# A change to a kernel

A Trainium2 kernel in raw Bass. Each change is traced through the code before it is run; then its result is given, and at the end why.

## The inputs

From the reference program:

~~~python
kernel_name = 'mk_metaformer_d1_conv_nhwc512_r4_4f874f'
~~~

The reference program's inputs, by name, type and shape:

~~~text
x: float32 [8, 16, 16, 128]
L0_conv_w_qkv: float32 [128, 384]
L0_conv_q_gamma: float32 [16]
L0_conv_q_beta: float32 [16]
L0_conv_k_gamma: float32 [16]
L0_conv_k_beta: float32 [16]
L0_ffn_gate_w: float32 [8, 128]
L0_ffn_gate_b: float32 [8]
L0_ffn_w1: float32 [8, 128, 512]
L0_ffn_b1: float32 [8, 512]
L0_ffn_w2: float32 [8, 512, 128]
L0_ffn_b2: float32 [8, 128]
~~~

## The kernel

This version passes the check below. Parts that the changes do not touch are left out, as marked.

~~~python
from contextlib import ExitStack
import numpy as np
import concourse.bass as bass
from concourse import mybir
F32 = mybir.dt.float32
F16 = mybir.dt.float16
BF16 = mybir.dt.bfloat16
I32 = mybir.dt.int32
U16 = mybir.dt.uint16
U32 = mybir.dt.uint32
ALU = mybir.AluOpType
ACT = mybir.ActivationFunctionType
AX = mybir.AxisListType.X
P = 128
HEADS, DH = 8, 16
TOPK = 2
CAP_FACTOR = 1.2
LN_C_EPS, LN_H_EPS, LN_T_EPS = 1e-6, 1e-5, 1e-5
UPPER_DIGITS = (3, 3, 4, 4)
LOWER_DIGITS = (3, 3, 3, 3, 4)
def build(nc, x, w_qkv, q_gamma, q_beta, k_gamma, k_beta, gate_w, gate_b, w1, b1, w2, b2, out):
    B, L, W, C = x.shape
    N = L * W
    T = B * N
    E, _, HID = w1.shape
    NT = T // P
    TPB = N // P
    HC = HID // P
    CAP = int(CAP_FACTOR * T / E)
    CHUNKS = [(c * P, min(P, CAP - c * P)) for c in range(-(-CAP // P))]
    NC = len(CHUNKS)
    LAST, HALF = NC - 1, P // 2
    assert CHUNKS[LAST][1] <= HALF and E % 2 == 0
    TE = NT * E
    ROW = C + E
    MAJ = 16
    SUB = P // MAJ
    CM = NC * SUB
    ROUNDS = [(half, sum(ds[i + 1:]), d) for half, ds in enumerate((UPPER_DIGITS, LOWER_DIGITS)) for i, d in enumerate(ds)]
    NR = len(ROUNDS)
    CAND = 2 ** max(d for _, _, d in ROUNDS) - 1
    CUTS = (0, 3 * NT // 8, 3 * NT // 4, NT)
    GATHERS_AFTER = (13, 1, 2, 1, 1, 2,)
    X_PARTS = [(0, 1), (1, 2), (2, B // 2), (B // 2, B)]
    def part_of(b):
        return next(n for n, (_, end) in enumerate(X_PARTS) if b < end)
    assert C == P and TE == P and HEADS * DH == C
    x_d = x.rearrange("b l w c -> (b l w) c").rearrange("(t p) c -> p t c", p=P)
    out_rows = out.rearrange("b l w c -> (b l w) c")
    out_d = out_rows.rearrange("(t p) c -> p t c", p=P)
    table = nc.dram_tensor("table", [T, ROW], F32, kind="Internal").ap()
    table_d = table.rearrange("(t p) c -> p t c", p=P)
    with ExitStack() as ctx:
        def sb(name, shape, dt=F32):
            return ctx.enter_context(nc.sbuf_tensor(name, shape, dt))
        def sem(name):
            return ctx.enter_context(nc.semaphore(name))
        x_sb = sb("x_sb", [P, NT, C])
        wqkv = sb("wqkv", [C, 3 * C])
        vecs = sb("vecs", [P, 4, DH])
        gate_rows = sb("gate_rows", [E, C])
        gate_bias = sb("gate_bias", [P, E])
        b1_rows = sb("b1_rows", [E * HC, P])
# ... lines 64 to 85 left out
        w_c = sb("w_c", [C, 3 * C])
        w_sum = sb("w_sum", [C, 2 * HEADS])
        q_rows = sb("q_rows", [1, 2, HEADS, DH])
        q_cols = sb("q_cols", [P, 2])
        kbeta_rows = sb("kbeta_rows", [P, HEADS, DH])
        stat = sb("stat", [P, NT, 6])
        mv = sb("mv", [P, NT, 2])
# ... lines 93 to 96 left out
        q_work = sb("q_work", [P, 2, T])
        qT, qsqT = q_work[:, 0, :], q_work[:, 1, :]
        kv = sb("kv", [P, NT, 2 * C])
        ksq = sb("ksq", [P, NT, C])
        kss = sb("kss", [P, NT, HEADS])
        kq_var = sb("kq_var", [P, NT, 2, HEADS])
        kq_std = sb("kq_std", [P, NT, 2, HEADS])
        kq_rstd = sb("kq_rstd", [P, NT, 2, HEADS])
        kn = ksq
        dots = sb("dots", [P, B, P])
# ... lines 107 to 115 left out
        shift2 = sb("shift2", [P, NT])
        gate_c = sb("gate_c", [E, C])
        gate_sum = sb("gate_sum", [E, 1])
        gateT = sb("gateT", [C, E])
        b1T = sb("b1T", [P, E * HC])
# ... lines 121 to 159 left out
        PAIR_ROWS = 2 * LAST + 1
# ... lines 161 to 166 left out
        y = q_work[:, :, :].rearrange("p a t -> p (a t)")[:, 0:E * NC * C].rearrange(
            "p (e n c) -> p e n c", e=E, n=NC)
        banks = [ctx.enter_context(nc.psum_tensor(f"bank{i}", [P, 512], F32)) for i in range(8)]
        ps_T, ps_q, ps_kv, ps_d, ps_o, ps_T1, ps_qss, misc = banks
        ps_logit = misc[:, 0:TE]
        ps_small = misc[:, 256:512]
        ps_run = banks[1][:, 0:2 * TE]
        ps_total = banks[1][:, 2 * TE:2 * TE + E]
        ps_h = [banks[1], banks[2], banks[3], banks[4]]
        ps_x = banks[0]
        ps_ys = [banks[5], banks[7]]
        ps_grid = banks[6]
        ps_cnt = banks[7]
        x_in = [sem(f"x_in{n}") for n in range(len(X_PARTS))]
        wqkv_in, vecs_in, gate_in, b_in, w1_in, w2_in = (sem(n) for n in (
            "wqkv_in", "vecs_in", "gate_in", "b_in", "w1_in", "w2_in"))
        pool_step, dve_step = sem("pool_step"), sem("dve_step")
        ident_ready, const_ready, warm_ready = sem("ident_ready"), sem("const_ready"), sem("warm_ready")
        wh_ready, wv_ready, wmean_done, wc_ready, vec_ready, gatec_ready = (
            sem("wh_ready"), sem("wv_ready"), sem("wmean_done"), sem("wc_ready"), sem("vec_ready"), sem("gatec_ready"))
        cols_T, cols_ready, eps_ready = sem("cols_T"), sem("cols_ready"), sem("eps_ready")
        small_T, small_ready, b1T_done = sem("small_T"), sem("small_ready"), sem("b1T_done")
        var_ready, std_ready, rstd_ready = sem("var_ready"), sem("std_ready"), sem("rstd_ready")
        T_done, T_copied = sem("T_done"), sem("T_copied")
        q_done, q_copied, kv_done, kv_copied = sem("q_done"), sem("q_copied"), sem("kv_done"), sem("kv_copied")
        qss_done, kqvar_ready, kqstd_ready, kqrstd_ready, kn_ready = (
            sem("qss_done"), sem("kqvar_ready"), sem("kqstd_ready"), sem("kqrstd_ready"), sem("kn_ready"))
        d_done, dots_ready, o_done, o_used, x1_ready = (
            sem("d_done"), sem("dots_ready"), sem("o_done"), sem("o_used"), sem("x1_ready"))
        var2_ready, std2_ready, shift2_ready, x2_ready = (
            sem("var2_ready"), sem("std2_ready"), sem("shift2_ready"), sem("x2_ready"))
        T1_done, T1_copied, logit_done = sem("T1_done"), sem("T1_copied"), sem("logit_done")
        shifted_ready, exp_ready, routed_ready = sem("shifted_ready"), sem("exp_ready"), sem("routed_ready")
        compared, summed, member_ready, run_done = (
            sem("compared"), sem("summed"), sem("member_ready"), sem("run_done"))
        onehot_ready, grid_done, grid_ready, index_done, index_ready = (
            sem("onehot_ready"), sem("grid_done"), sem("grid_ready"), sem("index_done"), sem("index_ready"))
        pair_gathered = [sem(f"pair_gathered{g}") for g in range(E // 2)]
        gathered = [sem(f"gathered{e}") for e in range(E)]
        xgT_done, xgT_ready, h_done, h_ready, y_done, y_ready = (
            sem("xgT_done"), sem("xgT_ready"), sem("h_done"), sem("h_ready"), sem("y_done"), sem("y_ready"))
        table_out, out_init = sem("table_out"), sem("out_init")
        added = [sem(f"added{e}") for e in range(E)]
        block = ctx.enter_context(nc.Block())
        def img(b):
            return slice(b * TPB, (b + 1) * TPB)
        def cols(b):
            return slice(b * N, (b + 1) * N)
        def xg_chunk(e, c):
            if c < LAST:
                return xg[:, e // 2, e % 2 * LAST + c, :]
            at = e % 2 * HALF
            return xg[at:at + CHUNKS[LAST][1], e // 2, 2 * LAST, :]
        STEPS = B + 5
        def live(b):
            return 0 <= b < B
        @block.sync
        def _(sp):
            for n, (b0, b1_) in enumerate(X_PARTS):
# ... lines 226 to 229 left out
                if n == 1:
                    for k, v in enumerate((q_gamma, q_beta, k_gamma, k_beta)):
                        sp.dma_start(vecs[:, k, :], v.partition_broadcast(P)).then_inc(vecs_in, 16)
                    sp.dma_start(gate_rows[:, :], gate_w).then_inc(gate_in, 16)
            sp.dma_start(gate_bias[:, :], gate_b.partition_broadcast(P)).then_inc(gate_in, 16)
            sp.dma_start(b1_rows[:, :], b1.rearrange("e (c p) -> (e c) p", p=P)).then_inc(b_in, 16)
            sp.dma_start(w1_sb[:, :, :], w1.rearrange("e c h -> c e h")).then_inc(w1_in, 16)
# ... lines 237 to 251 left out
        def _(pool):
            steps = [0]
            def link(ins):
                steps[0] += 1
                ins.then_inc(pool_step, 1)
                pool.wait_ge(pool_step, steps[0])
# ... lines 258 to 264 left out
            link(pool.memset(ones[:, :], 1.0))
            hm = head_mask[:, :].rearrange("p (h d) -> p h d", d=DH)
            link(pool.affine_select(out=hm, in_=ones[:, :].rearrange("p (h d) -> p h d", d=DH),
                                    compare_op=ALU.is_ge, fill=0.0, base=0,
                                    pattern=[[-DH, HEADS], [0, DH]], channel_multiplier=1))
            link(pool.affine_select(out=hm, in_=hm, compare_op=ALU.is_ge, fill=0.0, base=DH - 1,
                                    pattern=[[DH, HEADS], [0, DH]], channel_multiplier=-1))
            pool.tensor_scalar(head_mean[:, :], head_mask[:, :], 1.0 / N, None, ALU.mult).then_inc(const_ready, 1)
            def late_constants():
                link(pool.memset(upto[:, :], 0.0))
# ... lines 275 to 283 left out
                pool.iota(iota_cm[:, :], [[1, CM]], base=0, channel_multiplier=0, allow_small_or_imprecise_dtypes=True)
                link(pool.memset(spread[:, :, :], 0.0))
                pool.memset(tile_run[:, :, :, 0:1], 0.0)
                pool.memset(expert_run[:, :].rearrange("p (t e) -> p t e", e=E)[:, :, 0:1], 0.0)
                pool.affine_select(out=spread[:, :, :], in_=spread[:, :, :], compare_op=ALU.not_equal, fill=1.0,
                                   base=0, pattern=[[-MAJ, SUB], [1, P]], channel_multiplier=-1).then_inc(const_ready, 1)
            def scale_k(b):
                def by_head(a):
                    return a.rearrange("p t (h d) -> p t h d", d=DH)
                pool.wait_ge(kv_copied, 4 * b + 2)
                pool.wait_ge(kqrstd_ready, b + 1)
                link(pool.tensor_tensor(by_head(kn[:, img(b), :]), by_head(kv[:, img(b), 0:C]),
                                        kq_rstd[:, img(b), 0, :].unsqueeze(3).broadcast_to([P, TPB, HEADS, DH]), ALU.mult))
                pool.tensor_tensor(by_head(kn[:, img(b), :]), by_head(kn[:, img(b), :]),
                                   vecs[:, 2, :].unsqueeze(1).unsqueeze(1).broadcast_to([P, TPB, HEADS, DH]),
                                   ALU.mult).then_inc(kn_ready, 1)
            def residual(b):
                pool.wait_ge(o_used, b + 1)
                pool.tensor_tensor(x1[:, img(b), :], att[:, img(b), :], xb[:, img(b), :], ALU.add).then_inc(x1_ready, 1)
            pool.wait_ge(vecs_in, 64)
            pool.tensor_copy(q_rows[:, :, :, :], vecs[0:1, 0:2, :].unsqueeze(2).broadcast_to([1, 2, HEADS, DH]))
            pool.tensor_copy(kbeta_rows[:, :, :],
                             vecs[:, 3, :].unsqueeze(1).broadcast_to([P, HEADS, DH])).then_inc(vec_ready, 1)
            for s in range(STEPS):
                if live(s - 3):
                    residual(s - 3)
                if live(s - 1):
                    scale_k(s - 1)
            late_constants()
            def gather(e, c):
                pool.wait_ge(index_ready, e + 1)
                if c < LAST:
                    pool.indirect_dma_start(
                        out=xg_chunk(e, c), out_offset=None, in_=table,
                        in_offset=bass.IndirectOffsetOnAxis(ap=index[:, e, c:c + 1], axis=0)).then_inc(gathered[e], 16)
                else:
                    n = HALF + CHUNKS[LAST][1]
                    pool.indirect_dma_start(
                        out=xg[0:n, e // 2, 2 * LAST, :], out_offset=None, in_=table,
                        in_offset=bass.IndirectOffsetOnAxis(ap=index[0:n, e, NC:NC + 1], axis=0)
                    ).then_inc(pair_gathered[e // 2], 16)
            def scatter(e):
                if e == 0:
                    pool.wait_ge(out_init, 16 * B)
                else:
                    pool.wait_ge(added[e - 1], 16 * NC)
                for c, (_, n) in enumerate(CHUNKS):
                    pool.wait_ge(y_ready, NC * e + c + 1)
                    pool.indirect_dma_start(
                        out=out_rows, out_offset=bass.IndirectOffsetOnAxis(ap=index[0:n, e, c:c + 1], axis=0),
                        in_=y[0:n, e, c, :], in_offset=None, compute_op=ALU.add).then_inc(added[e], 16)
            pool.wait_ge(table_out, 16)
            order = []
# ... lines 337 to 341 left out
                if e >= 0:
                    scatter(e)
                n = GATHERS_AFTER[e + 1] if e + 1 < len(GATHERS_AFTER) else 0
                for next_e, c in order[done:done + n]:
                    gather(next_e, c)
                done += n
        @block.scalar
        def _(act):
            def copy_xT(b):
                act.wait_ge(T_done, b + 1)
                act.activation(xT[:, cols(b)], ps_T[:, 0:N], ACT.Copy).then_inc(T_copied, 1)
            def token_std(b):
                act.wait_ge(var_ready, b + 1)
                act.activation(std[:, img(b)], mv[:, img(b), 1], ACT.Sqrt, bias=eps[:, 0:1]).then_inc(std_ready, 1)
            act.wait_ge(eps_ready, 1)
            act.activation(sqrt_first[:, :], eps[:, 0:1], ACT.Sqrt)
            act.wait_ge(wqkv_in, 16)
            act.activation(w_h[:, 2 * C:3 * C], wqkv[:, 2 * C:3 * C], ACT.Copy).then_inc(wv_ready, 1)
            copy_xT(0)
            token_std(0)
            act.wait_ge(cols_T, 1)
            act.activation(q_cols[:, :], ps_small[:, 0:2], ACT.Copy).then_inc(cols_ready, 1)
            act.wait_ge(cols_ready, 1)
            for s in range(STEPS):
                if live(s + 1):
                    copy_xT(s + 1)
                if live(s - 1):
                    act.wait_ge(kqvar_ready, s)
                    act.activation(kq_std[:, img(s - 1), :, :], kq_var[:, img(s - 1), :, :], ACT.Sqrt,
                                   bias=zero1[:, :]).then_inc(kqstd_ready, 1)
                if live(s):
                    act.wait_ge(q_done, s + 1)
                    act.activation(qsqT[:, cols(s)], ps_q[:, 0:N], ACT.Square).then_inc(q_copied, 1)
                    act.activation(qT[:, cols(s)], ps_q[:, 0:N], ACT.Copy, scale=q_cols[:, 0:1]).then_inc(q_copied, 1)
                    src = ps_kv[:, :].rearrange("p (t c) -> p t c", t=TPB)
                    act.wait_ge(kv_done, s + 1)
                    act.activation(ksq[:, img(s), :], src[:, :, 0:C], ACT.Square).then_inc(kv_copied, 1)
                    act.activation(kv[:, img(s), 0:C], src[:, :, 0:C], ACT.Copy).then_inc(kv_copied, 1)
                    act.wait_ge(rstd_ready, s + 1)
                    for i in range(TPB):
                        t = s * TPB + i
                        act.activation(kv[:, t, C:2 * C], src[:, i, C:2 * C], ACT.Copy,
                                       scale=rstd[:, t:t + 1]).then_inc(kv_copied, 1)
                if live(s + 1):
                    token_std(s + 1)
                if live(s - 4):
                    act.wait_ge(T1_done, s - 3)
                    act.activation(x1T[:, cols(s - 4)], ps_T1[:, 0:N], ACT.Copy).then_inc(T1_copied, 1)
            act.wait_ge(var2_ready, 1)
            act.activation(std2[:, :], mv2[:, :, 1], ACT.Sqrt, bias=eps[:, 1:2]).then_inc(std2_ready, 1)
            act.wait_ge(shifted_ready, 1)
            act.activation(expd[:, :, :], shifted[:, :, :], ACT.Exp).then_inc(exp_ready, 1)
            act.wait_ge(shift2_ready, 1)
            for t in range(NT):
                act.activation(rows[:, t, 0:C], x1[:, t, :], ACT.Identity, bias=shift2[:, t:t + 1],
                               scale=rstd2[:, t:t + 1]).then_inc(x2_ready, 1)
            def tokens_in(e):
                act.wait_ge(xgT_done, e + 1)
                act.activation(xgT[:, e % 2, :], ps_x[:, 0:CAP], ACT.Copy).then_inc(xgT_ready, 1)
            act.activation(gelu_first[:, :], eps[:, 0:1], ACT.Gelu)
            tokens_in(0)
            for e in range(E):
                if e == 1:
                    tokens_in(1)
                for c in range(HC):
                    act.wait_ge(h_done, HC * e + c + 1)
                    if e >= 2 and c == 0:
                        act.wait_ge(y_done, NC * (e - 1))
                    act.activation(hid[:, e % 2, c, :], ps_h[c][:, 0:CAP], ACT.Gelu,
                                   bias=b1T[:, e * HC + c:e * HC + c + 1]).then_inc(h_ready, 1)
        @block.vector
        def _(dve):
            steps = [0]
            def link(ins):
                steps[0] += 1
                ins.then_inc(dve_step, 1)
                dve.wait_ge(dve_step, steps[0])
            def stats(b):
                dve.wait_ge(x_in[part_of(b)], 16)
                for t in range(b * TPB, (b + 1) * TPB):
                    ins = dve.bn_stats(stat[:, t, :], x_sb[:, t, :])
                link(ins)
                for t in range(b * TPB, (b + 1) * TPB):
                    ins = dve.bn_aggr(mv[:, t, :], stat[:, t, :])
                ins.then_inc(var_ready, 1)
            def stats_rest(b):
                dve.wait_ge(var_ready, b + 1)
                dve.tensor_scalar(eps_var[:, img(b)], mv[:, img(b), 1], LN_C_EPS, LN_H_EPS, ALU.add, ALU.mult)
                dve.wait_ge(std_ready, b + 1)
                dve.reciprocal(rstd[:, img(b)], std[:, img(b)]).then_inc(rstd_ready, 1)
            stats(0)
            dve.wait_ge(wqkv_in, 16)
            wv = wqkv[:, 0:2 * C].rearrange("p (h d) -> p h d", d=DH)
            link(dve.tensor_reduce(w_sum[:, :], wv, AX, ALU.add))
            dve.scalar_tensor_tensor(w_h[:, 0:2 * C].rearrange("p (h d) -> p h d", d=DH),
                                     w_sum[:, :].unsqueeze(2).broadcast_to([C, 2 * HEADS, DH]), -1.0 / DH, wv,
                                     ALU.mult, ALU.add).then_inc(wh_ready, 1)
            dve.memset(zero1[:, :], 0.0)
            stats_rest(0)
            stats(1)
            dve.wait_ge(wmean_done, 1)
            dve.tensor_tensor(w_c[:, :], w_h[:, :], ps_T1[:, 0:3 * C], ALU.subtract).then_inc(wc_ready, 1)
            dve.wait_ge(gate_in, 32)
            link(dve.tensor_reduce(gate_sum[:, :], gate_rows[:, :], AX, ALU.add))
            dve.scalar_tensor_tensor(gate_c[:, :], gate_sum[:, :].broadcast_to([E, C]), -1.0 / C, gate_rows[:, :],
                                     ALU.mult, ALU.add).then_inc(gatec_ready, 1)
            for b in range(2, 4):
                stats(b)
            stats_rest(1)
            for s in range(STEPS):
                if live(s - 1):
                    b = s - 1
                    token_part = eps_var[:, img(b)].unsqueeze(2).broadcast_to([P, TPB, HEADS])
                    dve.wait_ge(kv_copied, 4 * b + 1)
                    link(dve.tensor_reduce(kss[:, img(b), :], ksq[:, img(b), :].rearrange("p t (h d) -> p t h d", d=DH),
                                           AX, ALU.add))
                    dve.scalar_tensor_tensor(kq_var[:, img(b), 0, :], kss[:, img(b), :], 1.0 / DH, token_part,
                                             ALU.mult, ALU.add)
                    dve.wait_ge(qss_done, b + 1)
                    dve.scalar_tensor_tensor(kq_var[:, img(b), 1, :],
                                             ps_qss[:, 0:TPB * HEADS].rearrange("p (t h) -> p t h", h=HEADS), 1.0 / DH,
                                             token_part, ALU.mult, ALU.add).then_inc(kqvar_ready, 1)
                if s == 1:
                    dve.wait_ge(small_T, 1)
                    dve.tensor_copy(gateT[:, :], ps_small[:, 8:8 + E])
                if live(s - 3):
                    b = s - 3
                    dve.wait_ge(kqrstd_ready, b + 1)
                    dve.wait_ge(o_done, b + 1)
                    dve.tensor_tensor(att[:, img(b), :].rearrange("p t (h d) -> p t h d", d=DH),
                                      ps_o[:, 0:TPB * P].rearrange("p (t h d) -> p t h d", h=HEADS, d=DH),
                                      kq_rstd[:, img(b), 1, :].unsqueeze(3).broadcast_to([P, TPB, HEADS, DH]), ALU.mult)
                    dve.tensor_tensor(xb[:, img(b), :], x_sb[:, img(b), :],
                                      ps_o[:, TPB * P:TPB * P + P].unsqueeze(1).broadcast_to([P, TPB, P]),
                                      ALU.add).then_inc(o_used, 1)
                if live(s - 1):
                    dve.wait_ge(kqstd_ready, s)
                    dve.reciprocal(kq_rstd[:, img(s - 1), :, :], kq_std[:, img(s - 1), :, :]).then_inc(kqrstd_ready, 1)
                if live(s - 2):
                    b = s - 2
                    dve.wait_ge(d_done, b + 1)
                    dve.tensor_tensor(dots[:, b, :], ps_d[:, 0:P], head_mean[:, :], ALU.mult).then_inc(dots_ready, 1)
                if live(s + 3) and s + 3 >= 4:
                    stats(s + 3)
                if live(s - 4):
                    b = s - 4
                    dve.wait_ge(x1_ready, b + 1)
                    for i in range(TPB):
                        ins = dve.bn_stats(stat2[:, b * TPB + i, :], x1[:, b * TPB + i, :])
                    link(ins)
                    for i in range(TPB):
                        ins = dve.bn_aggr(mv2[:, b * TPB + i, :], stat2[:, b * TPB + i, :])
                    if b == B - 1:
                        ins.then_inc(var2_ready, 1)
                if live(s + 1) and s >= 1:
                    stats_rest(s + 1)
            dve.wait_ge(std2_ready, 1)
            link(dve.reciprocal(rstd2[:, :], std2[:, :]))
            def per_tile(s):
                return s[:, :].unsqueeze(2).broadcast_to([P, NT, E])
            dve.wait_ge(logit_done, B)
            link(dve.tensor_tensor(logit[:, :, :], ps_logit.rearrange("p (t e) -> p t e", e=E), per_tile(rstd2), ALU.mult))
            link(dve.tensor_tensor(logit[:, :, :], logit[:, :, :],
                                   gate_bias[:, :].unsqueeze(1).broadcast_to([P, NT, E]), ALU.add))
            link(dve.tensor_reduce(s1[:, :], logit[:, :, :], AX, ALU.max))
            dve.tensor_tensor(shifted[:, :, :], logit[:, :, :], per_tile(s1), ALU.subtract).then_inc(shifted_ready, 1)
            dve.scalar_tensor_tensor(shift2[:, :], mv2[:, :, 0], -1.0, rstd2[:, :], ALU.mult, ALU.mult).then_inc(shift2_ready, 1)
            dve.wait_ge(const_ready, 2)
            dve.wait_ge(exp_ready, 1)
            dve.scalar_tensor_tensor(g1[:, :, :], expd[:, :, :], 1.0, expd[:, :, :], ALU.is_lt, ALU.mult)
            link(dve.tensor_scalar(g2[:, :, :], expd[:, :, :], 1.0, None, ALU.is_ge))
            dve.tensor_reduce(s2[:, :], g1[:, :, :], AX, ALU.max)
            link(dve.tensor_reduce(s3[:, :], g2[:, :, :], AX, ALU.add))
            link(dve.scalar_tensor_tensor(s4[:, :], s3[:, :], TOPK - 0.5, s2[:, :], ALU.is_ge, ALU.max))
            link(dve.tensor_tensor(g2[:, :, :], expd[:, :, :], per_tile(s4), ALU.is_equal))
            dve.tensor_scalar(s5[:, :], s3[:, :], TOPK - 0.5, None, ALU.is_lt)
            dve.tensor_reduce(s1[:, :], expd[:, :, :], AX, ALU.add)
            link(dve.tensor_tensor_scan(g3[:, :, :].rearrange("p t e -> p (t e)"), expert_run[:, :],
                                        g2[:, :, :].rearrange("p t e -> p (t e)"), 0.0, ALU.mult, ALU.add))
            dve.reciprocal(s2[:, :], s1[:, :])
            dve.tensor_tensor(g1[:, :, :], expd[:, :, :], per_tile(s4), ALU.is_gt)
            link(dve.tensor_tensor(g3[:, :, :], g3[:, :, :], per_tile(s5), ALU.add))
            dve.tensor_tensor(prob[:, :, :], expd[:, :, :], per_tile(s2), ALU.mult)
            link(dve.scalar_tensor_tensor(g4[:, :, :], g3[:, :, :], float(TOPK), g2[:, :, :], ALU.is_le, ALU.mult))
            link(dve.tensor_tensor(g4[:, :, :], g4[:, :, :], g1[:, :, :], ALU.add))
            link(dve.tensor_tensor(g3[:, :, :], g4[:, :, :], prob[:, :, :], ALU.mult))
            bits = g3[:, :, :].rearrange("p t e -> p (t e)").bitcast(U16).rearrange("p (t e h) -> p t e h", e=E, h=2)
            link(dve.tensor_copy(upper[:, :, :], bits[:, :, :, 1]))
            for r, (half, shift, d) in enumerate(ROUNDS):
                n = 2 ** d - 1
                found = best[:, r + half, 0, :]
                if (half, r) == (1, len(UPPER_DIGITS)):
                    upper_found = best[:, r, 0, :].unsqueeze(1).broadcast_to([P, NT, E])
                    dve.tensor_tensor(below_all[:, :, :], upper[:, :, :], upper_found, ALU.is_gt)
                    link(dve.tensor_tensor(same_upper[:, :, :], upper[:, :, :], upper_found, ALU.is_equal))
                    dve.tensor_copy(thr_upper[:, :], best[:, r, 0, :])
                    link(dve.tensor_tensor(same_upper[:, :, :], same_upper[:, :, :], lower[:, :, :], ALU.mult))
                    dve.scalar_tensor_tensor(keys[:, :, :], below_all[:, :, :], float(2 ** 16 - 1), same_upper[:, :, :],
                                             ALU.mult, ALU.max)
                    dve.tensor_scalar(thr_upper[:, :], thr_upper[:, :], 16, None, ALU.logical_shift_left)
                link(dve.scalar_tensor_tensor(cand[:, r % 2, 0:n, :], digits[:, 0:n, :], float(2 ** shift),
                                              found.unsqueeze(1).broadcast_to([P, n, E]), ALU.mult, ALU.add))
                source = keys if half else upper
                for t0, t1 in zip(CUTS, CUTS[1:]):
                    dve.tensor_tensor(hits[:, r % 2, 0:n, t0:t1, :],
                                      source[:, t0:t1, :].unsqueeze(1).broadcast_to([P, n, t1 - t0, E]),
                                      cand[:, r % 2, 0:n, :].unsqueeze(2).broadcast_to([P, n, t1 - t0, E]),
                                      ALU.is_ge).then_inc(compared, 1)
                if r == 0:
# ... lines 551 to 557 left out
                link(dve.scalar_tensor_tensor(best[:, r + half, 1:1 + n, :],
                                              ps_cnt[:, 0:n * E].rearrange("p (n e) -> p n e", e=E), CAP - 0.5,
                                              cand[:, r % 2, 0:n, :], ALU.is_ge, ALU.mult))
                link(dve.tensor_reduce(best[:, r + half + 1, 0, :], best[:, r + half, 0:1 + n, :].rearrange("p n e -> p e n"),
                                       AX, ALU.max))
            link(dve.tensor_copy(thr_lower[:, :], best[:, NR + 1, 0, :]))
            link(dve.tensor_tensor(thr[:, :], thr_lower[:, :], thr_upper[:, :], ALU.bitwise_or))
            weight = g3[:, :, :].rearrange("p t e -> p e t")
            threshold = thr[:, :].bitcast(F32).unsqueeze(2).broadcast_to([P, E, NT])
            dve.tensor_tensor(member[:, 0], weight, threshold, ALU.is_gt)
            link(dve.tensor_tensor(member[:, 1], weight, threshold, ALU.is_equal))
            dve.tensor_tensor_scan(members[:, :, :, :].rearrange("p k e t -> p (k e t)"),
                                   tile_run[:, :, :, :].rearrange("p k e t -> p (k e t)"),
                                   member[:, :, :, :].rearrange("p k e t -> p (k e t)"), 0.0,
                                   ALU.mult, ALU.add).then_inc(member_ready, 1)
            dve.wait_ge(run_done, 1)
            run = ps_run.rearrange("p (k e t) -> p k e t", k=2, e=E)
            places = need[:, :].unsqueeze(2).broadcast_to([P, E, NT])
            link(dve.tensor_scalar(need[:, :], ps_total, -1.0, float(CAP), ALU.mult, ALU.add))
            dve.tensor_tensor(fits[:, :, :], run[:, 1], places, ALU.is_le)
            link(dve.tensor_tensor(capped[:, :, :], run[:, 1], places, ALU.min))
            dve.tensor_tensor(fits[:, :, :], fits[:, :, :], member[:, 1], ALU.mult)
            link(dve.tensor_tensor(pos[:, :, :], capped[:, :, :], run[:, 0], ALU.add))
            link(dve.tensor_tensor(taken[:, :, :], fits[:, :, :], member[:, 0], ALU.add))
            link(dve.tensor_tensor(pos[:, :, :], pos[:, :, :], taken[:, :, :], ALU.mult))
            link(dve.tensor_scalar(slot[:, :], pos[:, :, :].rearrange("p e t -> p (e t)"), 1.0, None, ALU.subtract))
            dve.tensor_scalar(maj[:, :], slot[:, :], MAJ - 1, None, ALU.bitwise_and)
            link(dve.tensor_scalar(cm[:, :], slot[:, :], MAJ.bit_length() - 1, None, ALU.logical_shift_right))
            def col(a, e, n):
                return a[:, e * NT:(e + 1) * NT].unsqueeze(2).broadcast_to([P, NT, n])
            def onehot_cm(e):
                dve.tensor_tensor(oh_cm[:, e], col(cm, e, CM), iota_cm[:, :].unsqueeze(1).broadcast_to([P, NT, CM]),
                                  ALU.is_equal)
            def onehot_maj(e):
                link(dve.tensor_tensor(oh_maj[:, e], col(maj, e, MAJ),
                                       iota_maj[:, :].unsqueeze(1).broadcast_to([P, NT, MAJ]), ALU.is_equal))
            def onehot_tok(e):
                dve.tensor_tensor(oh_tok[:, e], oh_maj[:, e], token_id[:, :].unsqueeze(2).broadcast_to([P, NT, MAJ]),
                                  ALU.mult).then_inc(onehot_ready, 1)
            def copy_grid(e):
                dve.wait_ge(grid_done, e + 1)
                dve.tensor_copy(grid[:, e, :], ps_grid[0:MAJ, 0:CM]).then_inc(grid_ready, 1)
            def copy_index(e):
                dve.wait_ge(index_done, e + 1)
                n = NC + e % 2
                dve.tensor_copy(index[:, e, 0:n], ps_grid[:, 64:64 + n]).then_inc(index_ready, 1)
            def tokens_in(e):
                dve.wait_ge(xgT_done, e + 1)
                if e >= 2:
                    dve.wait_ge(h_done, HC * (e - 1))
                dve.tensor_copy(xgT[:, e % 2, :], ps_x[:, 0:CAP]).then_inc(xgT_ready, 1)
            def weigh_bias(e):
                at, last = e % 2 * HALF, CHUNKS[LAST][1]
                tail = slice(at, at + last)
                mine = slice(e % 2 * LAST, (e % 2 + 1) * LAST)
                dve.wait_ge(xgT_done, e + 1)
                if e >= 2:
                    dve.wait_ge(y_ready, NC * (e - 1))
                dve.tensor_tensor(wb2[:, e % 2, 0:LAST, :], b2_sb[:, e, :].unsqueeze(1).broadcast_to([P, LAST, C]),
                                  xg[:, e // 2, mine, C + e:C + e + 1].broadcast_to([P, LAST, C]), ALU.mult)
                link(dve.tensor_scalar(wb2[tail, e % 2, LAST, :], b2_sb[tail, e, :], xg[tail, e // 2, 2 * LAST, C + e:C + e + 1],
                                       None, ALU.mult))
            def tokens_out(e):
                for c, (_, n) in enumerate(CHUNKS):
                    at = e % 2 * HALF if c == LAST else 0
                    own = slice(at, at + n)
                    dve.wait_ge(y_done, NC * e + c + 1)
                    dve.scalar_tensor_tensor(y[0:n, e, c, :], ps_ys[(NC * e + c) % 2][own, 0:C],
                                             xg_chunk(e, c)[:, C + e:C + e + 1], wb2[own, e % 2, c, :],
                                             ALU.mult, ALU.add).then_inc(y_ready, 1)
            onehot_cm(0)
            onehot_maj(0)
# ... lines 630 to 656 left out
        def _(pe):
            def keep_warm(bank, times, width=512):
                for _ in range(times):
                    pe.matmul(bank[:, 0:width], warm_rhs[:, 0:P], warm_rhs[:, 0:width], start=True, stop=True)
            def transpose_x(b):
                pe.wait_ge(x_in[part_of(b)], 16)
                if b == 0:
                    pe.wait_ge(ident_ready, 1)
                else:
                    pe.wait_ge(T_copied, b)
                for i in range(TPB):
                    ins = pe.transpose(ps_T[:, i * P:(i + 1) * P], x_sb[:, b * TPB + i, :], ident[:, :])
                ins.then_inc(T_done, 1)
            def project(b):
                pe.wait_ge(T_copied, b + 1)
                if b == 0:
                    pe.wait_ge(wc_ready, 1)
                else:
                    pe.wait_ge(q_copied, 2 * b)
                pe.matmul(ps_q[:, 0:N], w_c[:, 0:C], xT[:, cols(b)], start=True, stop=True).then_inc(q_done, 1)
                if b >= 1:
                    pe.wait_ge(kv_copied, 4 * b)
                for i in range(TPB):
                    t = b * TPB + i
                    ins = pe.matmul(ps_kv[:, i * 2 * C:(i + 1) * 2 * C], xT[:, t * P:(t + 1) * P],
                                    w_c[:, C:3 * C], start=True, stop=True)
                ins.then_inc(kv_done, 1)
            def sum_q(b):
                pe.wait_ge(q_copied, 2 * b + 1)
                if b == 0:
                    pe.wait_ge(const_ready, 1)
                else:
                    pe.wait_ge(kqvar_ready, b)
                for i in range(TPB):
                    t = b * TPB + i
                    ins = pe.matmul(ps_qss[:, i * HEADS:(i + 1) * HEADS], qsqT[:, t * P:(t + 1) * P],
                                    head_mask[:, ::DH], start=True, stop=True)
                ins.then_inc(qss_done, 1)
            def correlate(b):
                pe.wait_ge(kn_ready, b + 1)
                pe.wait_ge(kv_copied, 4 * (b + 1))
                if b >= 1:
                    pe.wait_ge(dots_ready, b)
                for i in range(TPB):
                    t = b * TPB + i
                    pe.matmul(ps_d[:, 0:P], kbeta_rows[:, :, :].rearrange("p h d -> p (h d)"), kv[:, t, C:2 * C], start=(i == 0), stop=False)
                for i in range(TPB):
                    t = b * TPB + i
                    ins = pe.matmul(ps_d[:, 0:P], kn[:, t, :], kv[:, t, C:2 * C], start=False, stop=(i == TPB - 1))
                ins.then_inc(d_done, 1)
            def attend(b):
                pe.wait_ge(q_copied, 2 * (b + 1))
                pe.wait_ge(dots_ready, b + 1)
                if b >= 1:
                    pe.wait_ge(o_used, b)
                for i in range(TPB):
                    t = b * TPB + i
                    pe.matmul(ps_o[:, i * P:(i + 1) * P], qT[:, t * P:(t + 1) * P], dots[:, b, :],
                              start=True, stop=True)
                pe.matmul(ps_o[:, TPB * P:TPB * P + P], q_cols[:, 1:2].broadcast_to([P, P]), dots[:, b, :],
                          start=True, stop=True).then_inc(o_done, 1)
            def transpose_x1(b):
                pe.wait_ge(x1_ready, b + 1)
                if b >= 1:
                    pe.wait_ge(T1_copied, b)
                for i in range(TPB):
                    ins = pe.transpose(ps_T1[:, i * P:(i + 1) * P], x1[:, b * TPB + i, :], ident[:, :])
                ins.then_inc(T1_done, 1)
            def gate(b):
                pe.wait_ge(T1_copied, b + 1)
                for i in range(TPB):
                    t = b * TPB + i
                    ins = pe.matmul(ps_logit[:, t * E:(t + 1) * E], x1T[:, t * P:(t + 1) * P], gateT[:, :],
                                    start=True, stop=True)
                ins.then_inc(logit_done, 1)
            pe.wait_ge(warm_ready, 1)
            keep_warm(ps_d, 4)
            transpose_x(0)
            keep_warm(ps_d, 3)
            pe.wait_ge(wv_ready, 1)
            pe.wait_ge(wh_ready, 1)
            pe.wait_ge(const_ready, 1)
            pe.matmul(ps_T1[:, 0:3 * C], col_mean[:, :], w_h[:, :], start=True, stop=True).then_inc(wmean_done, 1)
            pe.wait_ge(vec_ready, 1)
            for k in range(2):
                ins = pe.transpose(ps_small[:, k:k + 1], q_rows[0:1, k, :, :].rearrange("p h d -> p (h d)"), ident[0:1, 0:1])
            ins.then_inc(cols_T, 1)
            keep_warm(ps_d, 2)
            for s in range(STEPS):
                if live(s + 1):
                    transpose_x(s + 1)
                if live(s - 3):
                    attend(s - 3)
                if live(s - 1):
                    sum_q(s - 1)
                if live(s - 2):
                    correlate(s - 2)
                if live(s):
                    project(s)
                if s == 0:
                    pe.wait_ge(gatec_ready, 1)
                    pe.wait_ge(cols_ready, 1)
                    pe.transpose(ps_small[:, 8:8 + E], gate_c[:, :], ident[0:E, 0:E]).then_inc(small_T, 1)
                if live(s - 4):
                    transpose_x1(s - 4)
                if live(s - 5):
                    gate(s - 5)
            pe.wait_ge(b_in, 32)
            pe.transpose(ps_T[:, 0:E * HC], b1_rows[:, :], ident[0:E * HC, 0:E * HC]).then_inc(b1T_done, 1)
            keep_warm(ps_kv, 20)
            pe.wait_ge(const_ready, 2)
            for r, (_, _, d) in enumerate(ROUNDS):
                n = 2 ** d - 1
                for part, (t0, t1) in enumerate(zip(CUTS, CUTS[1:])):
                    pe.wait_ge(compared, (len(CUTS) - 1) * r + part + 1)
                    for t in range(t0, t1):
                        ins = pe.matmul(ps_cnt[:, 0:n * E], ones16[:, :], hits[:, r % 2, 0:n, t, :],
                                        start=(t == 0), stop=(t == NT - 1))
                ins.then_inc(summed, 1)
                keep_warm(ps_kv, 6, 2 * P)
# ... lines 777 to 781 left out
            def find_tokens(e):
                pe.wait_ge(onehot_ready, e + 1)
                if e >= 1:
                    pe.wait_ge(index_ready, e)
                for t in range(NT):
                    ins = pe.matmul(ps_grid[0:MAJ, 0:CM], oh_tok[:, e, t, :], oh_cm[:, e, t, :],
                                    start=(t == 0), stop=(t == NT - 1))
                ins.then_inc(grid_done, 1)
            def spread_tokens(e):
                pe.wait_ge(grid_ready, e + 1)
                by_chunk = grid[:, e, :].rearrange("a (c b) -> a c b", b=SUB)
                for b in range(SUB):
                    ins = pe.matmul(ps_grid[:, 64:64 + NC], spread[:, b, :], by_chunk[:, :, b],
                                    start=(b == 0), stop=(b == SUB - 1))
                half = slice(e % 2 * HALF, (e % 2 + 1) * HALF)
                for b in range(SUB // 2):
                    ins = pe.matmul(ps_grid[half, 64 + NC:64 + NC + 1], spread[:, b, 0:HALF], by_chunk[:, LAST:NC, b],
                                    start=(b == 0), stop=(b == SUB // 2 - 1))
                ins.then_inc(index_done, 1)
            def tokens_in(e):
                pe.wait_ge(gathered[e], 16 * LAST)
                pe.wait_ge(pair_gathered[e // 2], 16)
                if e >= 1:
                    pe.wait_ge(xgT_ready, e)
                for c, (at, n) in enumerate(CHUNKS):
                    rows_at = e % 2 * HALF if c == LAST else 0
                    own = slice(rows_at, rows_at + n)
                    ins = pe.transpose(ps_x[:, at:at + n], xg_chunk(e, c)[:, 0:C], ident[own, own])
                ins.then_inc(xgT_done, 1)
            def up_chunk(e, c):
                if e >= 1:
                    pe.wait_ge(h_ready, HC * (e - 1) + c + 1)
                pe.matmul(ps_h[c][:, 0:CAP], w1_sb[:, e, c * P:(c + 1) * P], xgT[:, e % 2, :],
                          start=True, stop=True).then_inc(h_done, 1)
            def up(e):
                pe.wait_ge(xgT_ready, e + 1)
                for c in range(HC):
                    up_chunk(e, c)
            def down_chunk(e, k):
                if NC * e + k >= 2:
                    pe.wait_ge(y_ready, NC * e + k - 1)
                at, n = CHUNKS[k]
                y_at = e % 2 * HALF if k == LAST else 0
                for c in range(HC):
                    if k == 0:
                        pe.wait_ge(h_ready, HC * e + c + 1)
                    ins = pe.matmul(ps_ys[(NC * e + k) % 2][y_at:y_at + n, 0:C], hid[:, e % 2, c, at:at + n],
                                    w2_sb[:, e, c, :], start=(c == 0), stop=(c == HC - 1))
                ins.then_inc(y_done, 1)
            def down(e):
                for k in range(NC):
                    down_chunk(e, k)
            def look_up(e0, e1):
                for e in range(e0, e1):
                    find_tokens(e)
                    keep_warm(ps_kv, 2)
                    spread_tokens(e)
                    keep_warm(ps_kv, 2)
# ... lines 840 to 878 left out
_INS = ['x', 'L0_conv_w_qkv', 'L0_conv_q_gamma', 'L0_conv_q_beta', 'L0_conv_k_gamma', 'L0_conv_k_beta',
        'L0_ffn_gate_w', 'L0_ffn_gate_b', 'L0_ffn_w1', 'L0_ffn_b1', 'L0_ffn_w2', 'L0_ffn_b2']
def kernel(**inputs):
# ... lines 882 to 887 left out
    for name in _INS:
        a = _np.ascontiguousarray(inputs[name])
        arrays[f"in_{name}_dram"] = a
        args.append(nc.dram_tensor(f"in_{name}_dram", a.shape, _mybir.dt.from_np(a.dtype), kind="ExternalInput").ap())
    shape = inputs['x'].shape
    out = nc.dram_tensor("out_0_dram", shape, _mybir.dt.float32, kind="ExternalOutput").ap()
# ... lines 894 to 897 left out
~~~

## The check

Each version is built for the chip and then run in the instruction-level simulator with its race detector on. The run must end, and the outputs must be finite and agree with the reference within bounds. A version can fail by a data race, a semaphore race, a deadlock, NaN or inf, wrong values, a read of memory that it has not written, or a refusal by the build. The simulator fills memory that was never written with NaN and refuses most reads of bytes that still belong to an earlier tile. The race detector takes semaphore waits and drains, with what follows from them, as order. Queue order serves between TensorE's matmuls and transposes, except in the row-tile case below; on another engine it does not order a compute instruction's write after an earlier compute instruction's read, whatever the distance. It also counts as data races, when nothing orders them, two engines on one PSUM bank and 32-partition quadrant, reads included; two matmuls from different row tiles of one tiling mode into one bank and quadrant; and two Pool instructions in which different Q7 cores both read or both write the same 16 partitions, the cores being counted from each operand's start partition. A wait on an engine's compute instruction covers its earlier compute instructions. Most reads of SBUF or PSUM bytes last written under another tensor's name are refused, padding included.

## Change 1, to the kernel above

~~~diff
--- before.py
+++ after.py
@@ -184,6 +184,7 @@
         ident_ready, const_ready, warm_ready = sem("ident_ready"), sem("const_ready"), sem("warm_ready")
         wh_ready, wv_ready, wmean_done, wc_ready, vec_ready, gatec_ready = (
             sem("wh_ready"), sem("wv_ready"), sem("wmean_done"), sem("wc_ready"), sem("vec_ready"), sem("gatec_ready"))
+        rows_ready = sem("rows_ready")
         cols_T, cols_ready, eps_ready = sem("cols_T"), sem("cols_ready"), sem("eps_ready")
         small_T, small_ready, b1T_done = sem("small_T"), sem("small_ready"), sem("b1T_done")
         var_ready, std_ready, rstd_ready = sem("var_ready"), sem("std_ready"), sem("rstd_ready")
@@ -301,7 +302,6 @@
                 pool.wait_ge(o_used, b + 1)
                 pool.tensor_tensor(x1[:, img(b), :], att[:, img(b), :], xb[:, img(b), :], ALU.add).then_inc(x1_ready, 1)
             pool.wait_ge(vecs_in, 64)
-            pool.tensor_copy(q_rows[:, :, :, :], vecs[0:1, 0:2, :].unsqueeze(2).broadcast_to([1, 2, HEADS, DH]))
             pool.tensor_copy(kbeta_rows[:, :, :],
                              vecs[:, 3, :].unsqueeze(1).broadcast_to([P, HEADS, DH])).then_inc(vec_ready, 1)
             for s in range(STEPS):
@@ -359,20 +359,26 @@
             act.activation(w_h[:, 2 * C:3 * C], wqkv[:, 2 * C:3 * C], ACT.Copy).then_inc(wv_ready, 1)
             copy_xT(0)
             token_std(0)
+            act.wait_ge(vecs_in, 64)
+            act.activation(q_rows[:, :, :, :], vecs[0:1, 0:2, :].unsqueeze(2).broadcast_to([1, 2, HEADS, DH]),
+                           ACT.Copy).then_inc(rows_ready, 1)
             act.wait_ge(cols_T, 1)
             act.activation(q_cols[:, :], ps_small[:, 0:2], ACT.Copy).then_inc(cols_ready, 1)
             act.wait_ge(cols_ready, 1)
             for s in range(STEPS):
                 if live(s + 1):
                     copy_xT(s + 1)
+                if live(s + 1):
+                    token_std(s + 1)
+                if live(s):
+                    act.wait_ge(q_done, s + 1)
+                    act.activation(qsqT[:, cols(s)], ps_q[:, 0:N], ACT.Square).then_inc(q_copied, 1)
+                    act.activation(qT[:, cols(s)], ps_q[:, 0:N], ACT.Copy, scale=q_cols[:, 0:1]).then_inc(q_copied, 1)
                 if live(s - 1):
                     act.wait_ge(kqvar_ready, s)
                     act.activation(kq_std[:, img(s - 1), :, :], kq_var[:, img(s - 1), :, :], ACT.Sqrt,
                                    bias=zero1[:, :]).then_inc(kqstd_ready, 1)
                 if live(s):
-                    act.wait_ge(q_done, s + 1)
-                    act.activation(qsqT[:, cols(s)], ps_q[:, 0:N], ACT.Square).then_inc(q_copied, 1)
-                    act.activation(qT[:, cols(s)], ps_q[:, 0:N], ACT.Copy, scale=q_cols[:, 0:1]).then_inc(q_copied, 1)
                     src = ps_kv[:, :].rearrange("p (t c) -> p t c", t=TPB)
                     act.wait_ge(kv_done, s + 1)
                     act.activation(ksq[:, img(s), :], src[:, :, 0:C], ACT.Square).then_inc(kv_copied, 1)
@@ -382,8 +388,6 @@
                         t = s * TPB + i
                         act.activation(kv[:, t, C:2 * C], src[:, i, C:2 * C], ACT.Copy,
                                        scale=rstd[:, t:t + 1]).then_inc(kv_copied, 1)
-                if live(s + 1):
-                    token_std(s + 1)
                 if live(s - 4):
                     act.wait_ge(T1_done, s - 3)
                     act.activation(x1T[:, cols(s - 4)], ps_T1[:, 0:N], ACT.Copy).then_inc(T1_copied, 1)
@@ -441,11 +445,7 @@
             stats(1)
             dve.wait_ge(wmean_done, 1)
             dve.tensor_tensor(w_c[:, :], w_h[:, :], ps_T1[:, 0:3 * C], ALU.subtract).then_inc(wc_ready, 1)
-            dve.wait_ge(gate_in, 32)
-            link(dve.tensor_reduce(gate_sum[:, :], gate_rows[:, :], AX, ALU.add))
-            dve.scalar_tensor_tensor(gate_c[:, :], gate_sum[:, :].broadcast_to([E, C]), -1.0 / C, gate_rows[:, :],
-                                     ALU.mult, ALU.add).then_inc(gatec_ready, 1)
-            for b in range(2, 4):
+            for b in range(2, 2):
                 stats(b)
             stats_rest(1)
             for s in range(STEPS):
@@ -462,6 +462,11 @@
                                              ps_qss[:, 0:TPB * HEADS].rearrange("p (t h) -> p t h", h=HEADS), 1.0 / DH,
                                              token_part, ALU.mult, ALU.add).then_inc(kqvar_ready, 1)
                 if s == 1:
+                    dve.wait_ge(gate_in, 32)
+                    link(dve.tensor_reduce(gate_sum[:, :], gate_rows[:, :], AX, ALU.add))
+                    dve.scalar_tensor_tensor(gate_c[:, :], gate_sum[:, :].broadcast_to([E, C]), -1.0 / C, gate_rows[:, :],
+                                             ALU.mult, ALU.add).then_inc(gatec_ready, 1)
+                if s == 3:
                     dve.wait_ge(small_T, 1)
                     dve.tensor_copy(gateT[:, :], ps_small[:, 8:8 + E])
                 if live(s - 3):
@@ -481,8 +486,8 @@
                     b = s - 2
                     dve.wait_ge(d_done, b + 1)
                     dve.tensor_tensor(dots[:, b, :], ps_d[:, 0:P], head_mean[:, :], ALU.mult).then_inc(dots_ready, 1)
-                if live(s + 3) and s + 3 >= 4:
-                    stats(s + 3)
+                if live(s + 1) and s + 1 >= 2:
+                    stats(s + 1)
                 if live(s - 4):
                     b = s - 4
                     dve.wait_ge(x1_ready, b + 1)
@@ -693,6 +698,8 @@
                                     head_mask[:, ::DH], start=True, stop=True)
                 ins.then_inc(qss_done, 1)
             def correlate(b):
+                if b == 0:
+                    pe.wait_ge(vec_ready, 1)
                 pe.wait_ge(kn_ready, b + 1)
                 pe.wait_ge(kv_copied, 4 * (b + 1))
                 if b >= 1:
@@ -737,23 +744,24 @@
             pe.wait_ge(wh_ready, 1)
             pe.wait_ge(const_ready, 1)
             pe.matmul(ps_T1[:, 0:3 * C], col_mean[:, :], w_h[:, :], start=True, stop=True).then_inc(wmean_done, 1)
-            pe.wait_ge(vec_ready, 1)
+            transpose_x(1)
+            pe.wait_ge(rows_ready, 1)
             for k in range(2):
                 ins = pe.transpose(ps_small[:, k:k + 1], q_rows[0:1, k, :, :].rearrange("p h d -> p (h d)"), ident[0:1, 0:1])
             ins.then_inc(cols_T, 1)
             keep_warm(ps_d, 2)
             for s in range(STEPS):
-                if live(s + 1):
+                if s >= 1 and live(s + 1):
                     transpose_x(s + 1)
+                if live(s):
+                    project(s)
                 if live(s - 3):
                     attend(s - 3)
                 if live(s - 1):
                     sum_q(s - 1)
                 if live(s - 2):
                     correlate(s - 2)
-                if live(s):
-                    project(s)
-                if s == 0:
+                if s == 2:
                     pe.wait_ge(gatec_ready, 1)
                     pe.wait_ge(cols_ready, 1)
                     pe.transpose(ps_small[:, 8:8 + E], gate_c[:, :], ident[0:E, 0:E]).then_inc(small_T, 1)
~~~

### Trace

1. The hunks, in order.
 - A new semaphore `rows_ready`.
 - Pool loses the `q_rows` copy; `vec_ready` now covers only `kbeta_rows`.
 - ACT gains the `q_rows` copy, with a wait on `vecs_in` at 64 and an increment of `rows_ready`.
 - In the ACT loop, `token_std(s + 1)` moves from late in the trip to just after `copy_xT(s + 1)`, and the `qsqT`/`qT` copies move ahead of the `kq_std` square root.
 - On DVE, the `gate_c` block leaves the preamble and `range(2, 4)` becomes `range(2, 2)`.
 - `gate_c` moves into trip s == 1, and the `gateT` copy moves from s == 1 to s == 3.
 - The in-loop statistics change from `stats(s + 3)` to `stats(s + 1)`.
 - On PE, `correlate(0)` waits on `vec_ready`, and `transpose_x(1)` is hoisted before the loop, with a wait on `rows_ready` next.
 - `project(s)` moves ahead of `attend`, and the gate transpose moves from s == 0 to s == 2.

2. `q_rows` on ACT. The source is `vecs[0:1, 0:2, :]`, filled by four DMAs that each add 16 to `vecs_in`, so `act.wait_ge(vecs_in, 64)` sees all of them complete. Pool still only reads `vecs`. The output is SBUF, on partition 0, with shape [1, 2, 8, 16], and ScalarE may read and write SBUF. PE reads `q_rows` after `pe.wait_ge(rows_ready, 1)`, which only this instruction increments. The new producer has its consumer ordered behind it.

3. `kbeta_rows`. Its PE readers are the matmuls of `correlate`. The first is `correlate(0)`, now guarded by `vec_ready` at 1. Later images follow on the same PE queue, so the removed early wait is replaced in time.

4. The preamble: can it get through? PE runs `transpose_x(0)` and then the `wmean` matmul, which needs `wv_ready` (ACT, before `copy_xT(0)`), `wh_ready` (DVE) and `const_ready` (Pool). `transpose_x(1)` waits for `T_copied` at 1, from ACT's `copy_xT(0)`, which needs only `T_done` at 1. ACT's `token_std(0)` needs `var_ready` at 1 from `stats(0)`. ACT then makes `q_rows`, PE makes `cols_T`, and ACT makes `q_cols`. No cycle appears here, and `ps_T` is rewritten only after it has been copied.

5. DVE before its loop. `stats(0)` and `stats(1)` bring `var_ready` to 2. `stats_rest(0)` uses `std_ready` at 1. With `range(2, 2)` empty, no further `stats` runs in the preamble. `stats_rest(1)` waits for `std_ready` at 2, which is ACT's `token_std(1)` in ACT trip 0. That call needs `copy_xT(1)` first (`T_done` at 2, already issued by the hoisted transpose) and `var_ready` at 2, which holds. DVE therefore enters its loop with `var_ready` at 2 and `rstd_ready` at 2.

6. Trip 0 on the other engines. PE's `project(0)` has `T_copied` at 1 and `wc_ready` at 1, and raises `q_done` and `kv_done` to 1. ACT makes `qsqT` and `qT` (`q_copied` 2), then `ksq` and `kv` with `rstd_ready` at 1. With TPB copies of v, the constant 4 per image in `kv_copied` implies TPB = 2, so `kv_copied` reaches 4. On DVE, `live(0 - 1)` is false, `live(1) and 1 >= 2` is false, and `stats_rest(1)` is skipped by `s >= 1`. DVE trip 0 does nothing.

7. Trip 1 on ACT. The first call is `copy_xT(2)`, needing `T_done` at 3. PE's `transpose_x(2)` has `T_copied` at 2, so it comes once its input has landed. Next is the moved `token_std(2)`: `act.wait_ge(var_ready, b + 1)` with b = 2, so `var_ready` must reach 3. Who supplies the third increment? Only `stats` increments `var_ready`, and the third call is `stats(2)`.

8. Trip 1 on DVE, in the order of the code. With `live(0)`, b = 0: `kv_copied` at 1 holds. `qss_done` at 1 comes from PE's `sum_q(0)`, which follows `project(1)` in PE trip 1. `project(1)` needs `T_copied` at 2, `q_copied` at 2 and `kv_copied` at 4, all met by ACT trip 0. `sum_q(0)` therefore runs and `kqvar_ready` becomes 1. The `gate_c` block needs only `gate_in` at 32, from two DMAs on the sync queue. `live(-2)` is false.

9. The next DVE instruction is a wait: `dve.wait_ge(kqstd_ready, s)` with s = 1. The increment comes from ACT's `kq_std` square root for image 0, in ACT trip 1, which now stands after `token_std(2)`. The call `stats(s + 1)`, that is `stats(2)`, stands further down in the same DVE trip. So DVE waits for `kqstd_ready` 1, held behind ACT's wait for `var_ready` 3, held behind DVE's own `stats(2)`.

10. Could another path break the cycle? In the old code `stats(2)` and `stats(3)` ran in the preamble, and `token_std(s + 1)` came after the square root, so `var_ready` led by two images. Both margins are gone. `var_ready` has no other producer in the printed lines, and `kqstd_ready` has one, in the ACT loop. Waits on these streams are met in program order, so neither engine can step past. B is at least 4, because the old preamble ran `stats(2)` and `stats(3)`, so `live(2)` is true and trip 1 does reach this.

11. The remaining places, briefly. PE's gate transpose at s == 2 needs `gatec_ready` from DVE trip 1, and the `gateT` copy at s == 3 follows; `gate(0)` comes at s == 5, after `T1_copied`, whose chain passes through DVE work later than trip 3. These are consistent but never reached. Moving `project(s)` ahead of `attend` uses waits met by trip s - 1. No unordered access was found before the stop: `ps_q` is rewritten only after `q_copied` 2, `ps_kv` after `kv_copied` 4, and `ps_T` after `T_copied`.

12. Forecast: the run stops in trip 1, with ACT at `var_ready` 3 and DVE at `kqstd_ready` 1, on every schedule. PE, Pool and the later stages then starve. No race or bad operand was seen ahead of it, so a deadlock is expected as the first failure.

Verdict before the run: it deadlocks (chance of passing: 2 in 100).

### Result

The version deadlocked.

~~~text
DeadlockException: Deadlock detected!
simulate(): machine quiescent with 43 timeline(s) still parked — deadlock:
  core 0 I-118: parked on SemWait { wait: SyncWait { sync_type: semaphore, id: 140, ant_name: Some("kqrstd_ready"), wait_mode: sem_ge_imm, wait_value: Some(1), wait_reg: None }, receive_overhead_ns: 35 }
  core 0 I-1265: parked on SemWait { wait: SyncWait { sync_type: semaphore, id: 134, ant_name: Some("q_copied"), wait_mode: sem_ge_imm, wait_value: Some(4), wait_reg: None }, receive_overhead_ns: 29 }
  core 0 I-408: parked on SemWait { wait: SyncWait { sync_type: semaphore, id: 128, ant_name: Some("var_ready"), wait_mode: sem_ge_imm, wait_value: Some(3), wait_reg: None }, receive_overhead_ns: 8 }
[cut]
~~~

## Trying a fix

Steps 7 to 9 found it. I-408 at `var_ready` 3 is ACT's `token_std(2)`. I-118 at `kqrstd_ready` 1 is Pool's `scale_k(0)`, and I-1265 at `q_copied` 4 is PE's `project(2)`. The repair is to run `stats(s + 1)` before DVE's `kqstd_ready` wait.

~~~diff
--- before.py
+++ after.py
@@ -480,4 +480,6 @@
                                       ps_o[:, TPB * P:TPB * P + P].unsqueeze(1).broadcast_to([P, TPB, P]),
                                       ALU.add).then_inc(o_used, 1)
+                if live(s + 1) and s + 1 >= 2:
+                    stats(s + 1)
                 if live(s - 1):
                     dve.wait_ge(kqstd_ready, s)
@@ -487,6 +489,4 @@
                     dve.wait_ge(d_done, b + 1)
                     dve.tensor_tensor(dots[:, b, :], ps_d[:, 0:P], head_mean[:, :], ALU.mult).then_inc(dots_ready, 1)
-                if live(s + 1) and s + 1 >= 2:
-                    stats(s + 1)
                 if live(s - 4):
                     b = s - 4
~~~

In trip s, `var_ready` reaches s + 2 before DVE waits for `kqstd_ready` s, so ACT passes `token_std(s + 1)`. Of the DVE waits ahead of it, `qss_done` s and `o_done` s - 2 rest on ACT and DVE work of trip s - 1, and no new cycle appears. Counts stay the same, and the `kss` link still orders the `eps_var` read. The remaining risk is a fault in the moved gate work or `q_rows`, whose waits look complete. Chance of passing: 90 in 100.

The patched version passed the check.

The pass confirms the cycle and that raising `var_ready` before DVE's `kqstd_ready` wait cures it; the patched version was not run on a chip. No wait was added, and every move of the change stays. What it gives up is slack: DVE's reciprocal for image s - 1 now stands behind `stats(s + 1)` in the same trip. By the code, `token_std(s + 1)` placed after ACT's square root would also serve; that was not run.

## Why change 1 failed

Each engine meets its waits in its own program order, so a producer must not stand behind a wait that its consumer serves only later. The rule comes from the code. Before the change, `stats(2)` and `stats(3)` ran ahead of the DVE loop, and `token_std(s + 1)` followed the square root. The Trainium skill's page on debugging hangs names unsatisfiable semaphore waits as a cause of hangs, so a chip would be expected to hang too.

The trace in hindsight. The forecast before the run was right. Steps 7 to 9 decided it, and step 10 rightly found no other producer to break the cycle.

Step 11 holds as well. The first `T1_copied` stands in ACT trip 4 behind `act.wait_ge(kqvar_ready, s)` with s = 4, and DVE raises that fourth `kqvar_ready` in its trip 4, after the `gateT` copy. The data path through `x1_ready` and `o_used`, which DVE raises in trip 3 just after the `gateT` copy, gives the same order.

The trace named no second fault, and none appeared. The patched version keeps `q_rows` on ACT, the hoisted `transpose_x(1)`, the early `project(s)` and the later gate work, and its pass bears them out for the check.

To carry over. When a wait is moved earlier on one engine, or its producer is moved later on another, count the semaphore at the first trip that needs it, and see whether the producer stands behind a wait that the first engine serves only afterwards.
